# A change to a kernel

A Trainium2 kernel in raw Bass. Each change is traced through the code before it is run; then its result is given, and at the end why.

## The inputs

From the reference program:

~~~python
kernel_name = 'mk_adaln_d1_jaxref_r4_bd6188'
_drawn_inputs = setup_inputs
def setup_inputs(seed: int=0):
    np.random.seed(seed)
    _w = jnp.asarray
    def _L0_attn_setup():
        import jax, jax.numpy as jnp
        import numpy as np
        D_MODEL = 256
        N_HEADS = 16
        SEQ_LEN = 512
        BATCH = 4
        D_HEAD = D_MODEL // N_HEADS
        key = jax.random.key(seed)
        ks = jax.random.split(key, 5)
        s = 1.0 / np.sqrt(D_MODEL)
        x = jax.random.normal(ks[0], (BATCH, SEQ_LEN, D_MODEL), dtype=jnp.float32)
        W_qkv = jax.random.uniform(ks[1], (3 * D_MODEL, D_MODEL), jnp.float32, -s, s)
        b_qkv = jax.random.uniform(ks[2], (3 * D_MODEL,), jnp.float32, -s, s)
        W_o = jax.random.uniform(ks[3], (D_MODEL, D_MODEL), jnp.float32, -s, s)
        b_o = jax.random.uniform(ks[4], (D_MODEL,), jnp.float32, -s, s)
        return {'x': x, 'W_qkv': W_qkv, 'b_qkv': b_qkv, 'W_o': W_o, 'b_o': b_o}
    _L0_attn_in = _L0_attn_setup()
    def _L0_ffn_setup():
        import jax, jax.numpy as jnp
        import numpy as np
        D_MODEL, D_FF, N_EXPERTS, TOP_K = (256, 512, 8, 2)
        B, S = (2, 512)
        key = jax.random.key(seed)
        k1, k2, k3, k4 = jax.random.split(key, 4)
        scale = 0.02
        return {'x': jax.random.normal(k1, (B, S, D_MODEL), dtype=jnp.float32), 'gate_w': jax.random.normal(k2, (D_MODEL, N_EXPERTS), dtype=jnp.float32) * scale, 'w1': jax.random.normal(k3, (N_EXPERTS, D_MODEL, D_FF), dtype=jnp.float32) * scale, 'w2': jax.random.normal(k4, (N_EXPERTS, D_FF, D_MODEL), dtype=jnp.float32) * scale}
    _L0_ffn_in = _L0_ffn_setup()
    _L0_c = _w((lambda *s: np.random.randn(*s).astype(np.float32) * 0.05)(4, 256))
    _L0_wmod = _w((lambda *s: np.random.randn(*s).astype(np.float32) * 0.05)(256, 6 * 256) * 256 ** (-0.5))
    _d = {'L0_attn_x': _L0_attn_in['x'], 'L0_attn_W_qkv': _L0_attn_in['W_qkv'], 'L0_attn_b_qkv': _L0_attn_in['b_qkv'], 'L0_attn_W_o': _L0_attn_in['W_o'], 'L0_attn_b_o': _L0_attn_in['b_o'], 'L0_ffn_gate_w': _L0_ffn_in['gate_w'], 'L0_ffn_w1': _L0_ffn_in['w1'], 'L0_ffn_w2': _L0_ffn_in['w2'], 'L0_c': _L0_c, 'L0_wmod': _L0_wmod}
    _x0 = _d['L0_attn_x']
    _d['L0_attn_x'] = jax.random.normal(jax.random.fold_in(jax.random.key(seed), 1), (4, 1024, 256), dtype=_x0.dtype)
    del _x0
    return _d
def setup_inputs(seed=0):
    import zlib
    import numpy as np
    out = dict(_drawn_inputs(seed))
    spreads = {}
    factors = {'L0_attn_W_qkv': 7.467,
     'L0_attn_b_qkv': 8.0,
     'L0_attn_W_o': 5.903,
     'L0_attn_b_o': 21.513,
     'L0_ffn_gate_w': 4.912,
     'L0_ffn_w1': 4.274,
     'L0_ffn_w2': 4.233,
     'L0_c': 3.062,
     'L0_wmod': 3.011}
    for name, (base, spread) in spreads.items():
        noise = np.random.default_rng([zlib.crc32(name.encode()), seed]).standard_normal(out[name].shape)
        drawn = base * np.exp(spread * noise) if base else spread * noise
        out[name] = jnp.asarray(drawn.astype(out[name].dtype))
    for name, factor in factors.items():
        out[name] = (out[name] * factor).astype(out[name].dtype)
    return out
~~~

## The kernel

This version passes the check below. Parts that the changes do not touch are left out, as marked.

~~~python
import struct
from contextlib import ExitStack
import concourse.bass as bass
from concourse import mybir
F32 = mybir.dt.float32
FR = mybir.dt.float32r
BF16 = mybir.dt.bfloat16
I32 = mybir.dt.int32
U32 = mybir.dt.uint32
ACT = mybir.ActivationFunctionType
ALU = mybir.AluOpType
AX = mybir.AxisListType
B, T, D, H = 4, 1024, 256, 16
NT = T // 128
E, FF = 8, 512
NG = 4 * B
NEG = -1.0e30
EPS = 1e-5
# ... lines 19 to 25 stand in the diff
NA = -(-((B - 1) * T * 2 - E * 127) // 128)
NL = (B - 1) * T * 2 // 128 + E
PAIRS = (6, 16)
# ... lines 29 to 40 left out
LEAD = 34
# ... lines 42 to 47 stand in the diff
def maxima(g):
# ... lines 49 to 56 stand in the diff
    f, j, _ = SCORES[n]
    return j >= 4 * f
def schedule():
# ... lines 60 to 66 left out
    def place(w, k, parts):
        at.setdefault(NW * w + k, []).append(parts)
    def stats(b):
        return ([(min(n, 1), ("stat", b, n)) for n in range(NT)]
                + [(0.5, ("rstd", 1, b, n, 2)) for n in range(16)])
    def opening():
        def split(half):
# ... lines 74 to 85 stand in the diff
            parts.append((d, ("stat2", b, n)))
            d = 1 if n % pace == pace - 1 else 0
        parts += [(d if n == 0 else rest if n % (n4 if pace > 1 else 1) == 0 else 0, ("rstd", 2, b, n, 2)) for n in range(16)]
        return parts + [(1 if tp else wait, ("h2", b, tp)) for tp in range(4)] + [(1, ("h2st", b))]
    def recip(u, wait=11):
        return [(0, ("lsum", u)), (wait, ("recip", u)), (1, ("lrec", u)), (1, ("lrep", u))]
    def logits(b, tp, rest=0.5):
        return [(0, ("lgt", b, tp)), (1, ("lg", b, tp)), (rest, ("top", b, tp, 0)), (rest, ("top", b, tp, 1))]
    def route(s, rest, many=1):
        return [(0 if n % many else rest, ("route", s, n)) for n in range(NR)]
    def table(s, at, rest, late):
        steps, places = seg_tiles(s) * 2 // PAIRS[s], []
# ... lines 98 to 102 left out
    def combine(n):
        return [(0, ("comb", n)), (0.5, ("out_st", n))]
    def one(*step):
        return [(0, step)]
    nw = NW
# ... lines 108 to 113 stand in the diff
            for half in range(2):
                for k, step in zip((0, 1, 2.5, 3.5), (("norm", b, half, 0), ("norm", b, half, 1), ("tr", b, 0, half), ("tr", b, 1, half))):
# ... lines 116 to 120 left out
        for tp in range(4):
# ... lines 122 to 138 left out
        for tp, k in enumerate((20, 22, 23, 25)):
# ... lines 140 to 142 left out
        for tp in range(4):
            place(4 * b + 8, 9 + 2 * tp, logits(b, tp))
    place(NG - 3, 4, ln2(B - 2, 2, 2))
    for tp in range(4):
# ... lines 147 to 149 left out
    for k, parts in table(0, 12, 0.5, 2):
# ... lines 151 to 186 left out
        for f, n0, n1 in ((0, 0, 8), (1, 8, nw)):
# ... lines 188 to 210 left out
    def place(k, parts):
        at.setdefault(k, []).append(parts)
    place(0, recip(2 * B - 1, 1))
    place(4, one("div", 2 * B - 1))
    for tp in range(4):
        place(5 + tp, one("out", B - 1, tp))
    place(9, ln2(B - 1, 1, 4, 1, 6))
    for tp in range(4):
        place(15 + tp, logits(B - 1, tp, 0))
    place(20, route(1, 1, 2))
    for k, parts in table(1, 26, 1, 1):
# ... lines 222 to 253 left out
def seg_tiles(s):
# ... lines 255 to 261 stand in the diff
SIGNALS = {
    "warm": {},
    "clear": {},
    "mod": {"px": 1, "mod": 2},
# ... lines 266 to 273 left out
    "trd": {"px": 1, "mod": 1},
    "qka": {},
    "v": {"px": 1, "v": 1},
# ... lines 277 to 285 stand in the diff
    "score": {"st": 1, "exp": 1},
# ... lines 287 to 289 left out
    "recip": {"recip": 1},
# ... lines 291 to 297 stand in the diff
    "bias": {"gbo": lambda b, tp: int(tp == 0), "bias": 1},
# ... lines 299 to 318 left out
    "turnh": {"ft": 1, "hhi": 1, "hlo": 1},
# ... lines 320 to 334 stand in the diff
        self.sem, self.n, self.before, self.after = sem, 0, {}, {}
class Lane:
    def __init__(self, eng):
        self.eng, self.seen = eng, {}
    def wait_ge(self, sig, value):
        if value > self.seen.get(sig, 0):
            self.eng.wait_ge(sig.sem, value)
            self.seen[sig] = value
def adaln_block(nc, x, wqkvT, b_qk, b_v, woT, b_o, gate_w, w1, w2, cT, wmod, iota, out):
# ... lines 344 to 348 left out
    with ctx:
        ident = sb("ident", [128, 128])
        identb = sb("identb", [128, 128], BF16)
# ... lines 352 to 363 left out
        OM = sb("OM", [128, B * NT, E], BF16)
        CC = sb("CC", [128, 25, E])
        TI = sb("TI", [128, E], I32)
        TF = sb("TF", [128, 4, E])
        CU = [sb(f"CU{i}", [128, 4 + E]) for i in range(6)]
# ... lines 369 to 382 left out
        LOW = sb("LOW", [128, 128], BF16)
        ONE = sb("ONE", [128, 128], BF16)
        XN = sb("XN", [128, 4, D])
# ... lines 386 to 394 left out
        hT = sb("hT", [128, 2, T], F32, att)
        W = sb("W", [128, 2, 768], F32, att)
        SF = sb("SF", [128, 2, 512], F32, att)
        V = [sb("V0", [128, NT, H, 17], F32, att)]
        SP = sb("SP", [128, 3, 2, T], BF16, att)
        ZR = sb("ZR", [3, T], BF16, att)
        QK = sb("QK", [128, 3, 4, 2, T], BF16, att)
# ... lines 402 to 405 left out
        MK = sb("MK", [128, 512], BF16, att)
# ... lines 407 to 413 left out
        OP = sb("OP", [128, 2, T], F32, att)
        LP = sb("LP", [128, T], F32, att)
        LC = LP[:, 0:64]
        BVB = LP[:, 0:256].rearrange("p (c n) -> p c n", c=2)
        WO = sb("WO", [128, 2, D], F32, att)
        BQ = sb("BQ", [128, 4], F32, att)
        BV = sb("BV", [128, 2], F32, att)
        CS = sb("CS", [128, 2, B], F32, att)
        TM = sb("TM", [128, 2, D], F32, att)
        GBO = TM[:, 0, :]
        WM0 = LP[:, :].rearrange("p (k n) -> p k n", k=2)
        WM1 = OP
# ... lines 426 to 428 left out
        HOTS = [[sb("OLO0", [128, 2, PAIRS[0], 128], BF16, hot), sb("OHI0", [128, 2, PAIRS[0], NL], BF16, hot),
# ... lines 430 to 436 left out
        XT = sb("XT", [128, 2, 2, 2, 128], FR, ffn)
        HS = sb("HS", [128, 2, FF], F32, ffn)
# ... lines 439 to 444 left out
        YG = [sb(f"YG{i}", [128, 2, D], F32, end) for i in range(4)]
        XR = [sb(f"XR{i}", [128, D], F32, end) for i in range(4)]
# ... lines 447 to 454 left out
        last = ExitStack()
# ... lines 456 to 458 left out
        PX = ps("PX", [128, 512])
        pat = ExitStack()
        PS = [ps(f"PS{i}", [128, 512], pat) for i in range(3)]
        PM = [ps(f"PM{i}", [128, 512], pat) for i in range(3)]
        PO = ps("PO", [128, 512], pat)
        pat.close()
        pff = ExitStack()
        PHT = [ps(f"PHT{i}", [128, 4, 128], pff) for i in range(2)]
        PY = [ps("PY0", [128, 512], pff)]
        PXT = ps("PXT", [128, 4, 128], pff)
        PH = [ps(f"PH{i}", [128, 512], pff) for i in range(2)]
        PY.append(ps("PY1", [128, 512], pff))
# ... lines 471 to 477 stand in the diff
        H2D = nc.dram_tensor("H2D", [B * T, D], F32).ap()
        YT = nc.dram_tensor("YT", [EMPTY + B * T * 2, D], F32).ap()
        LR = nc.dram_tensor("LR", [2 * B, 8, T], F32).ap()
        order = schedule()
        names = dict.fromkeys(n for by in (FIRST, *SIGNALS.values()) for n in by)
        S = {n: Signal(ctx.enter_context(nc.semaphore(f"s_{n}"))) for n in names}
# ... lines 484 to 506 left out
        def after(name, *step):
            return S[name], S[name].after[step]
# ... lines 509 to 517 left out
        def turned(lane, b, half):
            if (b, half) == (0, 0):
                lane.wait_ge(*after("hT", "tr", 0, 0, 0))
                lane.wait_ge(*after("mod", "trd"))
            else:
                lane.wait_ge(*after("hT", "tr", b, 1, half))
# ... lines 524 to 531 left out
        def raw(e):
            if 4 <= e < 6:
                return G3R[:, 4 * (e - 4):4 * (e - 3), :]
# ... lines 535 to 544 stand in the diff
            return X2[b].rearrange("(t p) d -> p t d", p=128)
        def store_wait(lane, tiles):
            for t in range(tiles - 4, tiles):
                lane.wait_ge(*after(f"ys{t % 4}", "ystore", t))
        def yo_done(lane, t):
            lane.wait_ge(*after("yo_d" if t < NL else "yo_a", "down", t))
        def od_wait(lane, g):
            lane.wait_ge(*after(f"od{g % 2}", "od", g))
# ... lines 553 to 568 stand in the diff
                    if part == 2:
                        sub_done(sp, (u, which, n), "qk_lo")
# ... lines 571 to 578 stand in the diff
                    sp.wait_ge(*after("gt", "gates"))
# ... lines 580 to 585 left out
                elif kind == "rep":
                    g, half = a
                    r, u = slot_of(g), g // 2
                    if g >= 3:
                        sp.wait_ge(*after("st", "score", g - 3, len(SCORES) - 1, 1))
# ... lines 591 to 602 stand in the diff
                        eng.dma_start(WO[:, :, :], woT.rearrange("(k p) n -> p k n", p=128)).then_inc(S["ld_o"].sem, 16)
                    elif g == 1:
                        eng.dma_start(xt(2 * NT, 3 * NT), x[2].rearrange("(t p) d -> p t d", p=128)).then_inc(S["ld_x2"].sem, 16)
                        eng.dma_start(GW[:, :, :], gate_w.rearrange("(k p) n -> p k n", p=128)).then_inc(S["ld_gw"].sem, 16)
                        eng.dma_start(IO[:, :], iota.partition_broadcast(128)).then_inc(S["ld_io"].sem, 16)
# ... lines 608 to 631 stand in the diff
                        eng.dma_start(xt(3 * NT, 4 * NT), x[3].rearrange("(t p) d -> p t d", p=128)).then_inc(S["ld_x3"].sem, 16)
                elif kind == "od":
                    g = a[0]
                    b, gi = g // 4, g % 4
                    c, h0 = gi // 2, 4 * (gi % 2)
# ... lines 637 to 672 left out
                elif kind == "wload":
                    i, e = a
                    if i == 0:
# ... lines 676 to 678 left out
                        else:
                            sp.wait_ge(*after("px", "qk", 2 * B - 1, 1, 1))
# ... lines 681 to 688 stand in the diff
                        if e < 4:
# ... lines 690 to 698 left out
                elif kind == "gat":
# ... lines 700 to 707 left out
                                          ).then_inc(S["gbb"].sem, 16)
# ... lines 709 to 715 left out
                    eng.dma_start(XR[r][:, :], X2[b, 128 * (n % NT):128 * (n % NT) + 128, :]).then_inc(S[f"yg{r}"].sem, 16)
                    store_wait(sp, NL if n < 3 * NT else NF)
                    eng.dma_start(YG[r][:, :, :], YT[EMPTY + 256 * n:EMPTY + 256 + 256 * n, :].rearrange("(k p) d -> p k d", p=128)
# ... lines 719 to 725 stand in the diff
                sp.wait_ge(S[f"o{i}"], S[f"o{i}"].n)
# ... lines 727 to 733 stand in the diff
                    po.wait_ge(S[newest[0]], done[newest[0]])
                done[name] += 1
                newest[:] = [name]
# ... lines 737 to 766 left out
            for step in order:
# ... lines 768 to 773 left out
                    eng.tensor_tensor(q, q, SP[:, 0, which, half * 512:(half + 1) * 512], ALU.subtract).then_inc(S["sub_p"].sem, 1)
                elif kind == "qk_lo" and a[0] > 0:
                    u, which, half = a
                    sl = slice(half * 512, (half + 1) * 512)
                    po.wait_ge(*after("mid", *step))
                    turn("sub_p")
# ... lines 780 to 789 stand in the diff
                    if 2 * u + 3 < NG:
                        po.wait_ge(*after("cp", "cmax", 2 * u + 3, 2, 5))
                    turn("div_p")
                    eng.tensor_tensor(OP[:, u % 2, :], OP[:, u % 2, :], LP[:, :], ALU.mult).then_inc(S["div_p"].sem, 1)
# ... lines 794 to 798 left out
                    eng.tensor_tensor(buf, buf, GA[:, b:b + 1, :].broadcast_to([128, 2, D]), ALU.mult).then_inc(S["om"].sem, 1)
# ... lines 800 to 803 left out
                    eng.tensor_tensor(xs, xs, buf, ALU.add).then_inc(S["om"].sem, 1)
# ... lines 805 to 811 left out
                        eng.tensor_tensor(GBO, GA[:, b, :], BO[:, :], ALU.mult).then_inc(S["gbo"].sem, 1)
                    po.wait_ge(*after("norm", "norm", b, 1, 1))
                    turn("bias")
                    eng.tensor_tensor(xs, xs, GBO.unsqueeze(1).broadcast_to([128, 2, D]), ALU.add).then_inc(S["bias"].sem, 1)
# ... lines 816 to 820 left out
                    eng.tensor_tensor(xs, xs, CBB[:, b:b + 1, :].broadcast_to([128, 2, D]), ALU.mult).then_inc(S["h2"].sem, 1)
                    po.wait_ge(S["h2"], S["h2"].before[step] + 1)
                    turn("h2")
                    eng.tensor_tensor(xs, xs, SBB[:, b:b + 1, :].broadcast_to([128, 2, D]), ALU.add).then_inc(S["h2"].sem, 1)
# ... lines 825 to 834 left out
                                      ALU.mult).then_inc(S["both"].sem, 1)
# ... lines 836 to 847 left out
                elif kind == "ystore":
                    t = a[0]
                    yo_done(po, t)
# ... lines 851 to 870 stand in the diff
                    ac.wait_ge(*after("px", *step))
                    xn_free(ac, step)
                    eng.activation(XN[0:32, 0, 0:128], PX[0:32, 0:128], ACT.Copy).then_inc(S["gt"].sem, 1)
                elif kind == "root":
                    b, h = a
                    sl = slice(b * NT + 4 * (h == 1), (b + 1) * NT - 4 * (h == 0))
                    ac.wait_ge(*after("stat", "stat", b, 3 if h == 0 else NT - 1))
                    ac.wait_ge(S["cu0"], 1)
                    eng.activation(VE[:, sl], MV[:, sl, 1], ACT.Sqrt, bias=EP[:, 0:1]).then_inc(S["cs"].sem, 1)
                elif kind == "norm" and a != [0, 0, 1]:
# ... lines 881 to 883 left out
# ... lines 884 to 892 stand in the diff
                    ac.wait_ge(*after("mod", "mod"))
                    eng.activation(hT[:, k, half * 512:(half + 1) * 512], bank(step)[:, :], ACT.Identity, bias=MOD[:, k, b:b + 1],
                                   scale=MOD[:, 2 + k, b:b + 1]).then_inc(S["hT"].sem, 1)
# ... lines 896 to 902 left out
                elif kind == "qk" and a[0] > 0:
# ... lines 904 to 909 left out
                    eng.activation(SF[:, n % 2, :], bank(step)[:, :], ACT.Identity,
                                   bias=BQ[:, 2 * which + u % 2:2 * which + u % 2 + 1]).then_inc(S["sf"].sem, 1)
                elif kind == "qk_hi" and a[0] == 0:
                    u, which, half = a
                    ac.wait_ge(*after("px", "qk", *a))
                    ac.wait_ge(S["ld_bq"], 16)
                    eng.activation(SP[:, 0, which, half * 512:(half + 1) * 512], bank(("qk", *a))[:, :], ACT.Identity,
                                   bias=BQ[:, 2 * which:2 * which + 1]).then_inc(S["hi"].sem, 1)
# ... lines 918 to 924 stand in the diff
                    g, n, i = a
                    f, j, pair = SCORES[n]
                    c0, m = 128 * max(0, j - 4 * f), ring_s[step]
# ... lines 928 to 1013 left out
                    eng.activation(YG[r][:, 0, :], YG[r][:, 0, :], ACT.Copy, scale=TW[:, 0, n:n + 1]).then_inc(S["cmb_a"].sem, 1)
        def vector_program(eng):
# ... lines 1016 to 1022 left out
            def route(dv, step, s, part):
# ... lines 1024 to 1123 left out
                else:
                    eng.tensor_copy(DF[:, 1, js], DI[:, js]).then_inc(rt.sem, 1)
                    dv.wait_ge(rt, c + 1)
                    eng.scalar_tensor_tensor(out=DF[:, 0, js], in0=DF[:, 1, js], scalar=-128.0, in1=pairs[:, js], op0=ALU.mult,
# ... lines 1128 to 1135 stand in the diff
                    eng.memset(PO[:, :], 0.0).then_inc(S["po0"].sem, 1)
                    eng.memset(ZR[:, :], 0.0).then_inc(S["neg"].sem, 1)
                    eng.memset(TK[:, :, :], 0.0).then_inc(S["tok0"].sem, 1)
                    for i in range(6):
                        eng.memset(CU[i][:, 0:4], 0.0).then_inc(S["cu0"].sem, 1)
                elif kind == "mod":
                    dv.wait_ge(*after("px", *step))
                    eng.tensor_copy(MOD[:, 0:4, :].rearrange("p a b -> p (a b)"), PX[:, 0:4 * B]).then_inc(S["mod"].sem, 1)
                    dv.wait_ge(S["mod"], 1)
                    eng.tensor_scalar(MOD[:, 2:4, :], MOD[:, 2:4, :], 1.0, None, ALU.add).then_inc(S["mod"].sem, 1)
# ... lines 1146 to 1158 left out
                elif kind in ("stat", "stat2"):
# ... lines 1160 to 1166 stand in the diff
                    dv.wait_ge(S["stat"], c)
                    eng.bn_stats(BNS[:, k, :], xt(m, m + 1)[:, 0, :]).then_inc(S["stat"].sem, 1)
                    dv.wait_ge(S["stat"], c + 1)
                    eng.bn_aggr(MV[:, m, :], BNS[:, k, :]).then_inc(S["stat"].sem, 1)
                elif kind == "root":
                    (b, h), c = a, S["rstd"].before[step]
                    sl = slice(b * NT + 4 * (h == 1), (b + 1) * NT - 4 * (h == 0))
                    dv.wait_ge(*after("cs", *step))
                    eng.reciprocal(RS[:, sl], VE[:, sl]).then_inc(S["rstd"].sem, 1)
                    dv.wait_ge(S["rstd"], c + 1)
                    eng.scalar_tensor_tensor(out=RT[:, sl], in0=MV[:, sl, 0], scalar=-1.0, in1=RS[:, sl], op0=ALU.mult,
# ... lines 1178 to 1184 stand in the diff
                    dv.wait_ge(*after("px", *step))
                    dv.wait_ge(*after("mod", "mod"))
                    eng.tensor_scalar(hT[:, 1, 0:512], bank(step)[:, :], MOD[:, 3, 0:1], MOD[:, 1, 0:1], ALU.mult,
                                      ALU.add).then_inc(S["mod"].sem, 1)
                elif kind == "rstd":
                    turn, b, n, h = a
# ... lines 1191 to 1220 left out
                    eng.scalar_tensor_tensor(out=SF[:, n % 2, :], in0=bank(("qk", *a))[:, :], scalar=BQ[:, 2 * which:2 * which + 1],
                                             in1=SP[:, 0, which, half * 512:(half + 1) * 512], op0=ALU.add,
                                             op1=ALU.subtract).then_inc(S["sub_d"].sem, 1)
                elif kind == "qk_lo":
                    u, which, half = a
                    sl = slice(half * 512, (half + 1) * 512)
# ... lines 1227 to 1234 stand in the diff
                        eng.tensor_tensor(SP[:, 2, which, sl], q, SP[:, 1, which, sl], ALU.subtract).then_inc(S["sub_d"].sem, 1)
                elif kind == "bvb":
# ... lines 1237 to 1243 stand in the diff
                elif kind == "max":
                    g, n = a
                    h, qt, k0, k1, diag = maxima(g)[n]
# ... lines 1247 to 1313 left out
                    eng.tensor_tensor(xs, xs, CBB[:, b:b + 1, :].broadcast_to([128, 2, D]), ALU.mult).then_inc(S["h2"].sem, 1)
                    dv.wait_ge(S["h2"], S["h2"].before[step] + 1)
                    eng.tensor_tensor(xs, xs, SBB[:, b:b + 1, :].broadcast_to([128, 2, D]), ALU.add).then_inc(S["h2"].sem, 1)
# ... lines 1317 to 1428 left out
                elif kind == "comb":
                    n = a[0]
                    r, c, sem = gat_ring(n), S["comb"].before[step], S["comb"].sem
                    dv.wait_ge(*after("cmb_a", "comb", n))
                    eng.scalar_tensor_tensor(out=YG[r][:, 0, :], in0=YG[r][:, 1, :], scalar=TW[:, 1, n:n + 1], in1=YG[r][:, 0, :],
                                             op0=ALU.mult, op1=ALU.add).then_inc(sem, 1)
# ... lines 1435 to 1443 stand in the diff
            def expert_of(t):
# ... lines 1445 to 1461 left out
            for step in order:
# ... lines 1463 to 1480 left out
                elif kind == "tr":
# ... lines 1482 to 1485 left out
                    for j in range(4):
                        last = eng.transpose(bank(step)[:, j * 128:(j + 1) * 128], XN[:, j, k * 128:(k + 1) * 128], ident[:, :])
                    last.then_inc(S["px"].sem, 1)
                elif kind == "trd":
                    px_free(pe, step)
# ... lines 1491 to 1496 stand in the diff
                    turned(pe, b, tp // 2)
                    px_free(pe, step)
                    for j in range(2):
                        n = 2 * tp + j
                        for k in range(2):
                            last = eng.matmul(bank(step)[:, j * 256:(j + 1) * 256], hT[:, k, n * 128:(n + 1) * 128],
                                              W[:, k, 512:768], start=(k == 0), stop=(k == 1))
                    last.then_inc(S["px"].sem, 1)
                elif kind in ("qka", "qk"):
# ... lines 1506 to 1512 stand in the diff
                        eng.matmul(bank(step)[:, :], W[:, 0, col:col + 128], hT[:, 0, half * 512:(half + 1) * 512], start=True,
# ... lines 1514 to 1519 stand in the diff
                    pe.wait_ge(S["po0"], 1)
                    for n in range(2):
                        eng.matmul(PO[:, 0:384], identb[:, :], MK[:, 0:384], start=True, stop=True)
                elif kind == "max":
                    g, n = a
                    h, qt, k0, k1, _ = maxima(g)[n]
                    m, r = ring_m[step], slot_of(g)
                    if g == 0 and n < NM0:
# ... lines 1528 to 1542 stand in the diff
                    px_free(pe, step)
                    pe.wait_ge(*after("cp", "cmax", g, f, 5))
# ... lines 1545 to 1551 stand in the diff
                elif kind == "score":
                    g, n, i = a
                    f, j, pair = SCORES[n]
                    c0, m, r, h = 128 * max(0, j - 4 * f), ring_s[step], slot_of(g), 2 * pair + i
                    pe.wait_ge(*after("crow", "crow", g, 2 if g else 1) if g or f else after("crow_a", "crow", 0, 0))
                    if m >= 3:
# ... lines 1558 to 1565 stand in the diff
                                          skip_group_check=True)
                    last.then_inc(S["st"].sem, 1)
                elif kind == "pv":
                    g, f, j = a
                    c0 = 128 * max(0, j - 4 * f)
# ... lines 1571 to 1721 left out
~~~

## The check

Each version is built for the chip and then run in the instruction-level simulator with its race detector on. The run must end, and the outputs must be finite and agree with the reference within bounds. A version can fail by a data race, a semaphore race, a deadlock, NaN or inf, wrong values, a read of memory that it has not written, or a refusal by the build. The simulator fills memory that was never written with NaN and refuses most reads of bytes that still belong to an earlier tile. The race detector takes semaphore waits and drains, with what follows from them, as order. Queue order serves between TensorE's matmuls and transposes, except in the row-tile case below; on another engine it does not order a compute instruction's write after an earlier compute instruction's read, whatever the distance. It also counts as data races, when nothing orders them, two engines on one PSUM bank and 32-partition quadrant, reads included; two matmuls from different row tiles of one tiling mode into one bank and quadrant; and two Pool instructions in which different Q7 cores both read or both write the same 16 partitions, the cores being counted from each operand's start partition. A wait on an engine's compute instruction covers its earlier compute instructions. Most reads of SBUF or PSUM bytes last written under another tensor's name are refused, padding included.

## Change 1, to the kernel above

~~~diff
--- before.py
+++ after.py
@@ -19,7 +19,8 @@
 NW = 24
 LAG = 3
 TWO_MINUS_ONES = struct.unpack("<f", struct.pack("<I", 0xBF80BF80))[0]
-WARM = 16
+WARM = 9
+KR = 99
 SLOTS = 5
 SEGS = ((0, 3), (3, 4))
 NF = (B * T * 2 + E * 127) // 128
@@ -42,6 +43,7 @@
 CROW = 1.5
 AHEAD = (17, 5)
 MOD2_AT = -20
+V0_AT = -14
 NEXT_QK = (-32, -36, -29, -22)
 SD1_AT, REP2_AT = -9, -5
 SCORES = [(f, j, p) for f in range(2) for j in range(4 * f + 4) for p in range(2)]
@@ -49,8 +51,7 @@
     return MAXES_G if g else MAXES_0
 def ahead(g, f):
     return 0 if g else AHEAD[f]
-ROWS = [(which, n, part) for which, parts in enumerate(((0, 0, 0, 1, 1, 2), (0, 1, 2, 0, 1, 0)))
-        for part in range(3) for n in range(6) if parts[n] == part]
+ROWS = [(which, n, first, many) for which, firsts in enumerate(((0, 0, 0), (2, 1, 0))) for n, first, many in zip((5, 3, 0), firsts, (1, 2, 3))]
 def slot_of(g):
     return (g - (NG - 3)) % 3
 def is_cut(n):
@@ -74,12 +75,11 @@
             return [(kind, 0, which, half) for which in range(2) for kind in ("qk", "qk_hi", "qk_lo")]
         stat = [("stat", 0, n) for n in range(NT)]
         first, second = split(0), split(1)
-        steps = stat[:4] + [("root", 0, 0), ("norm", 0, 0, 0), ("norm", 0, 0, 1), stat[4], ("mod",), ("clear",), ("tr", 0, 0, 0), ("trd",)]
-        steps += stat[5:] + [first[0], ("root", 0, 1), *first[1:3], ("norm", 0, 1, 0), *first[3:], ("norm", 0, 1, 1)]
-        steps += [("v", 0, 0), ("v", 0, 1), ("sd", 0, 0), ("rep", 0, 0)]
+        steps = stat[:4] + [("root", 0, 0), ("norm", 0, 0, 0), ("norm", 0, 0, 1), ("mod",), ("tr", 0, 0, 0), ("trd",)]
+        steps += stat[4:] + [first[0], ("root", 0, 1), *first[1:3], ("norm", 0, 1, 0), *first[3:], ("norm", 0, 1, 1)]
+        steps += [("v", 0, 0), ("v", 0, 1), ("clear",), ("sd", 0, 0), ("rep", 0, 0)]
         steps += [("stat", 1, n) for n in range(NT)] + [("tr", 0, 0, 1), ("tr", 0, 1, 1)] + second
-        steps += [("v", 0, 2), ("v", 0, 3), ("sd", 0, 1), ("rep", 0, 1)]
-        return steps + [("root", 1, 2)]
+        return steps + [("sd", 0, 1), ("rep", 0, 1), ("root", 1, 2)]
     def ln2(b, wait=3, pace=1, rest=0.5, n4=4):
         parts, d = [(0, ("x2", b))], 0
         for n in range(NT):
@@ -108,6 +108,8 @@
     place(-3, 0, [(0, step) for step in opening()])
     for i in range(8):
         place(0, MOD2_AT + i, one("mod2", i))
+    for tp in (2, 3):
+        place(0, V0_AT + tp, one("v", 0, tp))
     for b in range(B):
         w = 4 * b - 3
         if b:
@@ -255,7 +257,6 @@
     return (SEGS[s][1] - SEGS[s][0]) * NT
 ROUTE = ((5, 1, 3, 3, 2, 4, 2, 4, 4, 4, 5), (5, 1, 4, 4, 4, 5, 2, 4, 4, 5, 6))
 NR = len(ROUTE[0])
-LATE = ()
 RING = 10
 def gat_ring(n):
     return n % RING if n < 3 * NT else RING + n - 3 * NT
@@ -277,9 +278,9 @@
     "qk": {"px": 1, "sf": lambda u, *_: int(u > 0)},
     "qk_hi": {"hi": 1, "sub_d": lambda u, *_: int(u == 0), "sub_p": lambda u, *_: int(u > 0)},
     "qk_lo": {"mid": 1, "sub_d": lambda u, *_: int(u == 0), "sub_p": lambda u, *_: int(u > 0)},
-    "sd": {"wm0": lambda u, half: 16 * ((u, half) == (0, 0)), "sd0": lambda u, half: 16 if (u, half) == (0, 0) else 32, "sd1": 32, "sd2": 32},
-    "rep": {"rep_a": lambda g, half: 192 * (half == 0),
-            **{f"rep{i}": (lambda g, half, i=i: (208 if g >= 3 else 192) * (slot_of(g) == i and half > 0)) for i in range(3)}},
+    "sd": {"sd0": 48, "sd1": 48},
+    "rep": {"rep_a": lambda g, half: 96 * (half == 0),
+            **{f"rep{i}": (lambda g, half, i=i: (112 if g >= 3 else 96) * (slot_of(g) == i and half > 0)) for i in range(3)}},
     "max": {"m": 1, "mx": 1},
     "cmax": {"cp": 1},
     "crow": {"px": 1, "ct": 1, "cd": 16, "crow_a": lambda g, f: 16 * (f == 0), "crow": lambda g, f: 16 * (f > 0)},
@@ -291,7 +292,7 @@
     "lrec": {"lsum": 16},
     "lrep": {"lrep": 128},
     "div": {"div_d": lambda u: int(u == 6), "div_p": lambda u: int(u != 6)},
-    "bvb": {"bvb": 2},
+    "bvb": {"bvo": 2},
     "bvo": {"px": 1, "bvo": 0},
     "boa": {"bvo": 1},
     "out": {"px": 1, "oa": 1, "om": 2},
@@ -320,15 +321,15 @@
     "down": {"fy": 1, "yo_d": lambda t: int(t < NL), "yo_a": lambda t: int(t >= NL)},
     "ystore": {f"ys{i}": (lambda t, i=i: 16 * (t % 4 == i)) for i in range(4)},
     "gat": {f"yg{i}": (lambda n, i=i: 32 * (gat_ring(n) == i)) for i in range(RING + NT)},
-    "comb": {"cmb_a": 1, "comb": 2, "cmb_d": lambda n: int(n not in LATE), "cmb_p": lambda n: int(n in LATE)},
+    "comb": {"cmb_a": 1, "comb": 2, "cmb_d": 1},
     "out_st": {f"o{i}": (lambda n, i=i: 16 * (gat_ring(n) == i)) for i in range(RING + NT)},
 }
-FIRST = {"c0": 16, "gbb": 16 * B, "wm0": 16, "wm1": 16, "ld_xa": 16, "ld_x0": 16, "ld_x1": 16, "ld_x2": 16, "ld_x3": 16, "ld_w": 16, "ld_bq": 16, "ld_o": 48, "ld_gw": 16,
-         "ld_io": 32, "const": 13, "tok0": 1, "cu0": 7, "neg": 3, "neg_p": 4, "cs": 1, "po0": 1}
+FIRST = {"c0": 16, "gbb": 16 * B, "wm0": 16, "wm1": 16, "ld_xa": 32, "ld_x0": 16, "ld_x1": 16, "ld_x2": 16, "ld_x3": 16, "ld_w": 16, "ld_bq": 16, "ld_o": 48, "ld_gw": 16,
+         "ld_io": 32, "const": 13, "tok0": 1, "cu0": 7, "neg": 33, "neg_p": 2, "cs": 1, "po0": 1}
 PX_READER = {"mod": ("mod", 1), "mod2": ("mod2", 1), "gates": ("gt", 1), "tr": ("hT", 1), "trd": ("mod", 1), "v": ("v", 1), "qk": ("sf", 1),
              "crow": ("ct", 1), "bvo": ("bvo", 1), "out": ("oa", 1), "lgt": ("h2t", 1), "lg": ("lg", 1), "route": ("route", 1), "tok": ("tok", 1)}
 EARLY = {("tr", 0, 0, 0): 0, ("trd",): 1, ("qk", 0, 0, 0): 3, ("qk", 0, 1, 0): 4, ("tr", 0, 0, 1): 2, ("tr", 0, 1, 1): 5,
-         ("qk", 0, 0, 1): 0, ("qk", 0, 1, 1): 1, ("v", 0, 0): 3, ("v", 0, 1): 4, ("v", 0, 2): 5, ("v", 0, 3): 2}
+         ("qk", 0, 0, 1): 0, ("qk", 0, 1, 1): 1, ("v", 0, 0): 3, ("v", 0, 1): 4}
 XN_LAST = {"tr": "px", "gates": "gd", "out": "om", "lg": "px"}
 class Signal:
     def __init__(self, sem):
@@ -471,7 +472,7 @@
         pff.close()
         CD = nc.dram_tensor("CD", [NG, 96, 128], BF16).ap()
         CDH = nc.dram_tensor("CDH", [2, 48, 128], BF16).ap()
-        SD = nc.dram_tensor("SD", [2 * B, 3, 2, 128, T], BF16).ap()
+        SD = nc.dram_tensor("SD", [2 * B, 2, 3, 16, 8, T], BF16).ap()
         LD = nc.dram_tensor("LD", [2 * B, 8, T], F32).ap()
         GD = nc.dram_tensor("GD", [32, 128], F32).ap()
         X2 = nc.dram_tensor("X2", [B, T, D], F32).ap()
@@ -535,10 +536,8 @@
             return XN[:, :, :] if e == 6 else W2L[:, e].bitcast(F32)
         def sub_done(lane, key, stage):
             lane.wait_ge(*after("sub_d" if key[0] == 0 else "sub_p", stage, *key))
-        def sd_done(lane, u, part, half=2):
-            lane.wait_ge(*after(f"sd{part}", "sd", u, half if u else min(half, 1)))
-            if u == 0 and part == 0:
-                lane.wait_ge(*after("wm0", "sd", 0, 0))
+        def sd_done(lane, u, which, half=2):
+            lane.wait_ge(*after(f"sd{which}", "sd", u, half if u else min(half, 1)))
         def xt(n0, n1):
             return XA[:, n0:n1, :] if n0 < (B - 1) * NT else XB[:, n0 - (B - 1) * NT:n1 - (B - 1) * NT, :]
         def x2_tiles(b):
@@ -553,16 +552,19 @@
         def sync_program(eng):
             sp = Lane(eng)
             wm = wmod.rearrange("(k p) n -> p k n", p=128)
-            for half, name in enumerate(("ld_xa", "ld_x0")):
-                eng.dma_start(xt(4 * half, 4 * half + 4),
-                              x[0, 512 * half:512 * half + 512].rearrange("(t p) d -> p t d", p=128)).then_inc(S[name].sem, 16)
+            for n0, many, name in ((0, 2, "ld_xa"), (2, 2, "ld_xa"), (4, 4, "ld_x0")):
+                eng.dma_start(xt(n0, n0 + many),
+                              x[0, 128 * n0:128 * (n0 + many)].rearrange("(t p) d -> p t d", p=128)).then_inc(S[name].sem, 16)
+                if name == "ld_xa" and n0:
+                    eng.dma_start(WM0[:, :, :], wm[:, :, 0:512]).then_inc(S["wm0"].sem, 16)
             eng.dma_start(BQ[:, :], b_qk).then_inc(S["ld_bq"].sem, 16)
+            sp.wait_ge(S["ld_w"], 16)
             eng.dma_start(xt(NT, 2 * NT), x[1].rearrange("(t p) d -> p t d", p=128)).then_inc(S["ld_x1"].sem, 16)
-            def copy_row(g, half, which, n, part):
-                u, r, r0 = g // 2, slot_of(g), 64 * (g % 2)
+            def copy_rows(g, half, which, n, first, many):
+                u, r, h0 = g // 2, slot_of(g), 4 * (g % 2)
                 sl = slice(512 * (half == 1), T - 512 * (half == 0))
-                eng.dma_start(QK[16 * n:16 * n + 16, r, :, which, sl],
-                              SD[u, part, which, r0:r0 + 64, sl].rearrange("(h r) t -> r h t", r=16)
+                eng.dma_start(QK[16 * n:16 * (n + many), r, :, which, sl],
+                              SD[u, which, first:first + many, :, h0:h0 + 4, sl].rearrange("s r h t -> (s r) h t")
                               ).then_inc(S["rep_a" if half == 0 else f"rep{r}"].sem, 16)
             def store(u, half, part, which):
                 for n in ((half,) if half < 2 else (0, 1)):
@@ -571,8 +573,9 @@
                     else:
                         sp.wait_ge(*after(("hi", "mid")[part], ("qk_hi", "qk_lo")[part], u, which, n))
                 sl = slice(512 * (half == 1), T - 512 * (half == 0))
-                name = "wm0" if (u, half, part, which) == (0, 0, 0, 0) else f"sd{part}"
-                eng.dma_start(SD[u, part, which, :, sl], SP[:, part, which, sl]).then_inc(S[name].sem, 16)
+                place = 2 - part if which else part
+                eng.dma_start(SD[u, which, place, :, :, sl].rearrange("r h t -> h r t"), SP[:, part, which, sl]
+                              ).then_inc(S[f"sd{which}"].sem, 16)
             for step in order:
                 kind, *a = step
                 if kind == "gates":
@@ -591,12 +594,16 @@
                     if g == 1:
                         sp.wait_ge(*after(f"rep{slot_of(0)}", "rep", 0, 1))
                     if g >= 3:
-                        sp.wait_ge(S["neg"], 3)
+                        sp.wait_ge(S["neg"], 33)
                         eng.dma_start(QK[96:99, r, :, 0, :], ZR[:, :].unsqueeze(1).broadcast_to([3, 4, T])
                                       ).then_inc(S[f"rep{r}"].sem, 16)
-                    for which, n, part in sorted(ROWS[3:], key=lambda row: row[2]) if (g, half) == (0, 0) else ROWS:
-                        sd_done(sp, u, part, half)
-                        copy_row(g, half, which, n, part)
+                    for which, n, first, many in ROWS:
+                        sd_done(sp, u, which, half)
+                        copy_rows(g, half, which, n, first, many)
+                    if (g, half) == (0, 0):
+                        sp.wait_ge(S["neg_p"], 2)
+                        for i in (1, 2):
+                            eng.dma_start(QK[96:KR, slot_of(i), :, :, :], QK[96:KR, slot_of(0), :, :, :]).then_inc(S["neg"].sem, 16)
                     if (g, half) == (0, 1):
                         eng.dma_start(BV[:, :], b_v).then_inc(S["ld_o"].sem, 16)
                         eng.dma_start(BO[:, :], b_o.partition_broadcast(128)).then_inc(S["ld_o"].sem, 16)
@@ -608,24 +615,15 @@
                         eng.dma_start(PI[:, :], iota.rearrange("(p o) -> p o", o=1)).then_inc(S["ld_io"].sem, 16)
                 elif kind == "sd":
                     u, half = a
-                    if (u, half) == (0, 0):
-                        for part, which in ((0, 0), (1, 0), (0, 1), (2, 0)):
-                            store(0, 0, part, which)
-                        sp.wait_ge(*after("wm0", "sd", 0, 0))
-                        for which, n, part in ROWS[:3]:
-                            copy_row(0, 0, which, n, part)
-                        for part in (1, 2):
-                            store(0, 0, part, 1)
-                    else:
-                        for part in range(3):
-                            for which in range(2):
-                                store(u, half, part, which)
+                    for part, which in ((0, 0), (1, 0), (0, 1), (2, 0), (1, 1), (2, 1)):
+                        store(u, half, part, which)
                 elif kind == "crow":
                     g, f = a
                     sp.wait_ge(*after("ct", "crow", g, f))
                     n, cd = (96, CD[g]) if f == 2 else (48, CDH[f])
                     eng.dma_start(cd, CT[0:n, g % 2 if g else f, :]).then_inc(S["cd"].sem, 16)
                     sp.wait_ge(*after("cd", "crow", g, f))
+                    sp.wait_ge(S["neg"], 33)
                     eng.dma_start(QK[96:99, slot_of(g), :, 0, 512 * (f == 1):T - 512 * (f == 0)],
                                   cd.rearrange("(s h q) n -> s h (q n)", s=3, h=4)).then_inc(S["crow" if f else "crow_a"].sem, 16)
                     if (g, f) == (0, 1):
@@ -681,8 +679,8 @@
                             sp.wait_ge(*after("px", "v", B - 1, 3))
                             sub_done(sp, (2 * B - 1, 1, 1), "qk_lo")
                             sp.wait_ge(*after("pv", "pv", NG - 5, 1, 7))
-                            for part in range(3):
-                                sd_done(sp, 2 * B - 1, part)
+                            for which in range(2):
+                                sd_done(sp, 2 * B - 1, which)
                             sp.wait_ge(*after(f"rep{slot_of(NG - 1)}", "rep", NG - 1, 2))
                         eng.dma_start(W1L[:, e, :, :].bitcast(F32), w1[e].rearrange("(k p) f -> p k f", p=128)).then_inc(S[f"w0{e}"].sem, 16)
                     else:
@@ -719,7 +717,7 @@
                                   ).then_inc(S[f"yg{r}"].sem, 16)
                 elif kind == "out_st":
                     n = a[0]
-                    sp.wait_ge(*after("cmb_p" if n in LATE else "cmb_d", "comb", n))
+                    sp.wait_ge(*after("cmb_d", "comb", n))
                     eng.dma_start(out[n // NT, 128 * (n % NT):128 * (n % NT) + 128, :], XR[gat_ring(n)][:, :]
                                   ).then_inc(S[f"o{gat_ring(n)}"].sem, 16)
             for i in range(RING + NT):
@@ -727,7 +725,7 @@
         def gpsimd_program(eng):
             po = Lane(eng)
             const = S["const"].sem
-            done = {n: 0 for n in ("const", "sub_p", "neg_p", "gbo", "div_p", "om", "bias", "h2", "both", "cmb_p")}
+            done = {n: 0 for n in ("const", "sub_p", "neg_p", "gbo", "div_p", "om", "bias", "h2", "both")}
             newest = []
             def turn(name):
                 if newest:
@@ -780,10 +778,10 @@
                     eng.tensor_tensor(SP[:, 2, which, sl], SF[:, ring_sf[u, which, half] % 2, :], SP[:, 1, which, sl],
                                       ALU.subtract).then_inc(S["sub_p"].sem, 1)
                 elif kind == "clear":
-                    for g in (1, 2):
-                        for which, value in ((0, 0.0), (1, TWO_MINUS_ONES)):
-                            turn("neg_p")
-                            eng.memset(QK[96:128, slot_of(g), :, which, :].bitcast(F32), value).then_inc(S["neg_p"].sem, 1)
+                    po.wait_ge(*after("mod", "trd"))
+                    for which, value in ((0, 0.0), (1, TWO_MINUS_ONES)):
+                        turn("neg_p")
+                        eng.memset(QK[96:KR, slot_of(0), :, which, :].bitcast(F32), value).then_inc(S["neg_p"].sem, 1)
                 elif kind == "div" and a[0] != 6:
                     u = a[0]
                     po.wait_ge(*after("lrep", "lrep", u))
@@ -851,20 +849,12 @@
                     eng.indirect_dma_start(
                         YT, bass.IndirectOffsetOnAxis(ap=ROW[:, t:t + 1], axis=0), YO[:, t % 4, :], None,
                         bounds_check=EMPTY - 1 + B * T * 2, oob_is_err=True).then_inc(S[f"ys{t % 4}"].sem, 16)
-                elif kind == "comb" and a[0] in LATE:
-                    n = a[0]
-                    r = gat_ring(n)
-                    po.wait_ge(*after("comb", "comb", n))
-                    turn("cmb_p")
-                    eng.tensor_tensor(XR[r][:, :], YG[r][:, 0, :], XR[r][:, :], ALU.add).then_inc(S["cmb_p"].sem, 1)
         def scalar_program(eng):
             ac = Lane(eng)
             eng.dma_start(CS[:, :, :], cT.rearrange("(k p) b -> p k b", p=128)).then_inc(S["c0"].sem, 16)
-            eng.dma_start(WM0[:, :, :], wmod.rearrange("(k p) n -> p k n", p=128)[:, :, 0:512]).then_inc(S["wm0"].sem, 16)
-            eng.dma_start(W[:, :, :], wqkvT.rearrange("(k p) n -> p k n", p=128)).then_inc(S["ld_w"].sem, 16)
-            eng.dma_start(WM1[:, :, :], wmod.rearrange("(k p) n -> p k n", p=128)[:, :, 512:1536]).then_inc(S["wm1"].sem, 16)
             ac.wait_ge(S["c0"], 16)
             eng.activation(CS[:, :, :], CS[:, :, :], ACT.Silu).then_inc(S["cs"].sem, 1)
+            eng.dma_start(W[:, :, :], wqkvT.rearrange("(k p) n -> p k n", p=128)).then_inc(S["ld_w"].sem, 16)
             for step in order:
                 kind, *a = step
                 if kind == "gates":
@@ -884,9 +874,12 @@
                     else:
                         ac.wait_ge(*after("rstd", "root", b, 2 if b else half))
                     xn_free(ac, step)
-                    for n in range(b * NT + 4 * half + 2 * i, b * NT + 4 * half + 2 * i + 2):
+                    n0 = b * NT + 4 * half + 2 * i
+                    for n in range(n0, n0 + (1 if a == [0, 0, 0] else 2)):
                         eng.activation(XN[:, n % 4, :], xt(n, n + 1)[:, 0, :], ACT.Identity, bias=RT[:, n:n + 1],
                                        scale=RS[:, n:n + 1]).then_inc(S["norm"].sem, 1)
+                elif kind == "trd":
+                    eng.dma_start(WM1[:, :, :], wmod.rearrange("(k p) n -> p k n", p=128)[:, :, 512:1536]).then_inc(S["wm1"].sem, 16)
                 elif kind == "tr":
                     b, k, half = a
                     ac.wait_ge(*after("px", *step))
@@ -918,7 +911,7 @@
                 elif kind == "qk_hi":
                     u, which, half = a
                     ac.wait_ge(*after("sf", "qk", u, which, half))
-                    sd_done(ac, u - 1, 0)
+                    sd_done(ac, u - 1, which)
                     eng.activation(SP[:, 0, which, half * 512:(half + 1) * 512], SF[:, ring_sf[u, which, half] % 2, :],
                                    ACT.Copy).then_inc(S["hi"].sem, 1)
                 elif kind == "score":
@@ -1128,8 +1121,6 @@
                                              op1=ALU.add).then_inc(rt.sem, 1)
                     passed(dv, s, (4, 5, 6) if s == 0 else (4, 5, 6, 7), c + 2)
             eng.memset(EP[:, :], EPS).then_inc(S["cu0"].sem, 1)
-            eng.memset(QK[96:128, slot_of(0), :, 0, :].bitcast(F32), 0.0).then_inc(S["neg"].sem, 1)
-            eng.memset(QK[96:128, slot_of(0), :, 1, :].bitcast(F32), TWO_MINUS_ONES).then_inc(S["neg"].sem, 1)
             for step in order:
                 kind, *a = step
                 if kind == "clear":
@@ -1160,7 +1151,7 @@
                     b, n = a
                     m, k, c = b * NT + n, n % 2, S["stat"].before[step]
                     if kind == "stat":
-                        dv.wait_ge(S["ld_xa" if m < 4 else f"ld_x{b}"], 16)
+                        dv.wait_ge(S["ld_xa" if m < 4 else f"ld_x{b}"], 32 if 2 <= m < 4 else 16)
                     else:
                         dv.wait_ge(*after("om", "out", b, 3))
                         dv.wait_ge(*after("norm", "norm", b, 1, 1))
@@ -1178,7 +1169,7 @@
                                              op1=ALU.mult).then_inc(S["rstd"].sem, 1)
                 elif kind == "norm" and a == [0, 0, 1]:
                     dv.wait_ge(*after("rstd", "root", 0, 0))
-                    for n in (2, 3):
+                    for n in (1, 2, 3):
                         eng.tensor_scalar(XN[:, n, :], xt(n, n + 1)[:, 0, :], RS[:, n:n + 1], RT[:, n:n + 1], ALU.mult,
                                           ALU.add).then_inc(S["norm"].sem, 1)
                 elif kind == "trd":
@@ -1227,8 +1218,7 @@
                     q = SF[:, ring_sf[u, which, half] % 2, :]
                     sub_done(dv, (u, which, half), "qk_hi")
                     if u > 0:
-                        sd_done(dv, u - 1, 1)
-                        sd_done(dv, u - 1, 2)
+                        sd_done(dv, u - 1, which)
                     eng.tensor_copy(SP[:, 1, which, sl], q).then_inc(S["mid"].sem, 1)
                     if u == 0:
                         dv.wait_ge(*after("mid", *step))
@@ -1237,7 +1227,7 @@
                     dv.wait_ge(S["ld_o"], 48)
                     dv.wait_ge(*after("px", "mod"))
                     for c in range(2):
-                        eng.tensor_copy(BVB[:, c, :], BV[:, c:c + 1].broadcast_to([128, 128])).then_inc(S["bvb"].sem, 1)
+                        eng.tensor_copy(BVB[:, c, :], BV[:, c:c + 1].broadcast_to([128, 128])).then_inc(S["bvo"].sem, 1)
                 elif kind == "boa":
                     dv.wait_ge(*after("px", "bvo"))
                     eng.tensor_tensor(BO[:, :], PX[:, 0:D], BO[:, :], ALU.add).then_inc(S["bvo"].sem, 1)
@@ -1435,9 +1425,8 @@
                     dv.wait_ge(S["comb"], c + 1)
                     dv.wait_ge(S["gbb"], 16 * B)
                     eng.tensor_tensor(YG[r][:, 0, :], YG[r][:, 0, :], GB[:, n // NT, :], ALU.mult).then_inc(sem, 1)
-                    if n not in LATE:
-                        dv.wait_ge(S["comb"], c + 2)
-                        eng.tensor_tensor(XR[r][:, :], YG[r][:, 0, :], XR[r][:, :], ALU.add).then_inc(S["cmb_d"].sem, 1)
+                    dv.wait_ge(S["comb"], c + 2)
+                    eng.tensor_tensor(XR[r][:, :], YG[r][:, 0, :], XR[r][:, :], ALU.add).then_inc(S["cmb_d"].sem, 1)
         def tensor_program(eng):
             pe = Lane(eng)
             expert = {}
@@ -1491,6 +1480,8 @@
                     for j in range(4):
                         last = eng.transpose(bank(step)[:, j * 128:(j + 1) * 128], XN[:, j, 128:256], ident[:, :])
                     last.then_inc(S["px"].sem, 1)
+                    for n in range(3):
+                        eng.matmul(PM[2][:, :], identb[:, :], MK[:, :], start=True, stop=True)
                 elif kind == "v":
                     b, tp = a
                     pe.wait_ge(S["ld_w"], 16)
@@ -1506,7 +1497,7 @@
                     u, which, half = a
                     col = which * 256 + u % 2 * 128
                     pe.wait_ge(S["ld_w"], 16)
-                    turned(pe, u // 2, half)
+                    pe.wait_ge(*after("hT", "tr", u // 2, 0, half))
                     step = ("qk", *a)
                     px_free(pe, step)
                     if kind == "qka" or u != 1:
@@ -1514,6 +1505,7 @@
                                    stop=False)
                     if kind == "qka":
                         continue
+                    turned(pe, u // 2, half)
                     eng.matmul(bank(step)[:, :], W[:, 1, col:col + 128], hT[:, 1, half * 512:(half + 1) * 512], start=False,
                                stop=True).then_inc(S["px"].sem, 1)
                 elif kind == "warm":
@@ -1528,15 +1520,15 @@
                         pe.wait_ge(*after("rep_a", "rep", 0, 0))
                     else:
                         pe.wait_ge(*after(f"rep{r}", "rep", g, 2 if g else 1))
-                    pe.wait_ge(S["neg"], 2)
+                    pe.wait_ge(S["neg_p"], 2)
                     if g > 0:
-                        pe.wait_ge(S["neg_p"], 4)
+                        pe.wait_ge(S["neg"], 33)
                     if m >= 3:
                         pe.wait_ge(S["mx"], m - 2)
                     else:
                         bank_free(pe, m)
-                    eng.matmul(PM[m % 3][:, 0:128 * (k1 - k0)], QK[:, r, h, 0, qt * 128:(qt + 1) * 128],
-                               QK[:, r, h, 1, k0 * 128:k1 * 128], start=True, stop=True).then_inc(S["m"].sem, 1)
+                    eng.matmul(PM[m % 3][:, 0:128 * (k1 - k0)], QK[0:KR, r, h, 0, qt * 128:(qt + 1) * 128],
+                               QK[0:KR, r, h, 1, k0 * 128:k1 * 128], start=True, stop=True).then_inc(S["m"].sem, 1)
                 elif kind == "crow":
                     g, f = a
                     n, cp = (96, CP) if f == 2 else (48, CPH[:, f])
@@ -1545,7 +1537,7 @@
                     eng.transpose(PX[:, :].bitcast(BF16)[0:n, 0:128], cp.rearrange("p s h q -> p (s h q)") if f < 2 else
                                   cp[:, :, :, :].rearrange("p s h q -> p (s h q)"), identb[:, :]).then_inc(S["px"].sem, 1)
                 elif kind == "bvo":
-                    pe.wait_ge(*after("bvb", "bvb"))
+                    pe.wait_ge(*after("bvo", "bvb"))
                     px_free(pe, step)
                     eng.matmul(PX[:, 0:D], BVB[:, 0, :], WO[:, 0, :], start=True, stop=False)
                     eng.matmul(PX[:, 0:D], BVB[:, 1, :], WO[:, 1, :], start=False, stop=True).then_inc(S["px"].sem, 1)
@@ -1558,8 +1550,8 @@
                         pe.wait_ge(S["exp"], m - 2)
                     else:
                         bank_free(pe, 3 + m)
-                    last = eng.matmul(PS[m % 3][:, c0:512], QK[:, r, h, 1, j * 128:(j + 1) * 128],
-                                      QK[:, r, h, 0, 512 * f + c0:512 * f + 512], start=True, stop=True)
+                    last = eng.matmul(PS[m % 3][:, c0:512], QK[0:KR, r, h, 1, j * 128:(j + 1) * 128],
+                                      QK[0:KR, r, h, 0, 512 * f + c0:512 * f + 512], start=True, stop=True)
                     if is_cut(n):
                         pe.wait_ge(S["const"], 8)
                         last = eng.matmul(PS[m % 3][:, c0:c0 + 128], identb[:, :], MT[:, :], start=False, stop=True,
~~~

### Trace

1. Diff in order.
- `WARM` 9, `KR` 99, `V0_AT`; `ROWS` becomes 6 block copies.
- The opening is reordered; `("v",0,2)` and `("v",0,3)` move to positions -12 and -11 and leave `EARLY`.
- `LATE` and `cmb_p` go.
- Counts change: `sd0`/`sd1` 48, `rep_a` 96, `rep{i}` 96 or 112, `bvb` counts on `bvo`, `ld_xa` 32, `neg` 33, `neg_p` 2.
- `SD` takes a new layout, with `store` and `copy_rows`.
- SP splits the x load into three and issues WM0; ACT issues W after Silu and WM1 at `trd`.
- The clear memsets move to Pool on rows 96:99 of one slot, and DMAs copy them to the other slots.
- `norm` splits 1/3; `trd` gains three matmuls into `PM[2]`; `qk` waits later for its second half.
- Max and score contract over `0:KR`.

2. `ROWS`. For which 0: n=5 from place 0, n=3..4 from places 0,1, n=0..2 from places 0,1,2. For which 1: n=5 from place 2, n=3..4 from 1,2, n=0..2 from 0,1,2. With `place = 2 - part if which else part`, the products by n are (0,2), (1,1), (2,0), (0,1), (1,0), (0,0). The old set was (0,0), (0,1), (0,2), (1,0), (1,1), (2,0), so the same six products are summed.

3. SD layout. `SP` partition is 16h+r by the old `"(h r) t -> r h t"`. The store writes `[r, h]` through `"r h t -> h r t"`, an 8x16xT destination walked in partition order, and `h0 = 4 * (g % 2)` selects four heads. The bytes agree. The store's two sides have different ranks, [8,16,n] and [128,n], with equal element counts; the Trainium skill does not say that a builder refuses this. Nothing printed decides it.

4. Counts of `sd` and `rep`. Six stores, three per `which`, give 48 on each semaphore per call. Unit 0: after half 0 the value is 48, after half 1 it is 96. `sd_done(sp, 0, which, 0)` waits for 48. Could half 1's stores fill it? `rep` (0,0) waits for both semaphores on SP before `("sd",0,1)` issues anything, so only half 0 can supply 48. Rep sends 6 x 16 = 96, plus 16 for ZR at g >= 3, giving 112. These agree.

5. Rows 96..98. slot_of(0) = (-13)%3 = 2, slot_of(1) = 0, slot_of(2) = 1. Pool memsets slot 2 twice (`neg_p` 2); SP waits `neg_p` 2, then two DMAs fill slots 0 and 1 (32), and the ZR memset adds 1, so `neg` is 33. Every wait on `neg` is for 33, which only all three can meet. Is the copy's read of slot 2 overrun by `crow`? `sp.wait_ge(S["neg"], 33)` stands before the crow write. PE waits `neg_p` 2 at g=0 and `neg` 33 at g>0. Nothing reads rows 99..127 in max or score now: `QK[0:KR, ...]` stops at 99.

6. `bvb` on `bvo`. DVE adds 2, then `boa` adds 1 to reach 3. PE waits `after("bvo","bvb")` = 2. The reader entry `"bvo": ("bvo", 1)` counted from `before` gives 3, which is what `boa` produces. One engine increments, in order. The code of `px_free` is not printed.

7. `PM[2]` in `trd`. Bank 2's next user is `("tr",0,0,1)`, also TensorE, and its reader waits on a later `px`, which covers the three matmuls. The wait for MK stands in unseen lines. With `("v",0,2)` gone from `EARLY`, those steps use PX with reader `v`.

8. `norm`. ACT does tile 0, DVE does tiles 1, 2, 3; four increments in total as before, and each reads `RT` and `RS` after root. `qk` waits `("tr",b,0,half)` before k=0 and `turned` before k=1, matching the operand each matmul reads.

9. Queues at the start. ACT: CS load, wait `c0`, Silu, W, later WM1. SP waits `ld_w` 16 before x1, and W depends on nothing from SP, so no cycle. WM0 and WM1 have their own semaphores.

10. The x load. SP issues
`for n0, many, name in ((0, 2, "ld_xa"), (2, 2, "ld_xa"), (4, 4, "ld_x0"))`
each with `.then_inc(S[name].sem, 16)`. DMA A fills tiles 0,1 and DMA B fills tiles 2,3; both add 16 to `ld_xa`, and no wait stands between them. DVE's first `stat`, m=0, waits
`dv.wait_ge(S["ld_xa" if m < 4 else f"ld_x{b}"], 32 if 2 <= m < 4 else 16)`
so 16 for m=0 and m=1, and 32 for m=2 and m=3.

11. Does 16 prove that A landed? The value comes from A's 16 or B's 16, or from a mixture of the engines' single increments. The Trainium skill, on the DMA page, states that two in-flight DMAs sharing a semaphore let the first wait pass before the first has fully landed, and that completion is not FIFO per issuing engine. Issue order on SP therefore closes nothing. Could another line order it? DVE's earlier work is the EP memset and hidden setup; nothing printed makes DVE wait for all 32 before tile 0. `bn_stats(BNS[:, k, :], xt(m, m + 1)...)` for m=0 can read XA while A is still writing it.

12. Is it like the passing code's waits? There the loads of x had `ld_xa` and `ld_x0` apart, and the first SD store was even counted on `wm0` so that a partial wait had its own semaphore; `ld_o` is waited at its total of 48. The intermediate wait at 16 on two unordered DMAs is new here.

13. Remaining places. `comb` without `LATE` leaves the DVE add as it was with an empty tuple, and `cmb_d` counts 1 each. `sd_done(dv, u - 1, which)` covers parts 1 and 2 of that `which`, since `sd{which}` counts all three parts. ACT's `sd_done(ac, u - 1, which)` covers part 0 likewise.

14. Weighing. The count changes and the layout close. The one open place is met at the kernel's first vector statistic, on every schedule: a wait for 16 on `ld_xa` that either of two unordered DMA increments can meet. The same place could be reported as a data race on XA, but the ambiguous wait is the more direct form. The forecast is a semaphore race. The residual doubt is whether the simulator treats two DMAs of one queue as ordered.

Verdict before the run: it fails with a semaphore race (chance of passing: 21 in 100).

### Result

The version failed with a semaphore race.

~~~text
SemaphoreRace: DVE (I-4710) waits for semaphore $104 s_ld_xa >= 16, which can be met by SP (I-52) (incremented it to 16) and also by SP (I-53) (incremented it to 32): on hardware the wait may pass after either.
~~~

## Trying a fix

Steps 10 and 11 found this fault. The message's I-52 and I-53 are the loads of tiles 0,1 and 2,3 on SP, and DVE's I-4710 is the first `stat`, waiting `s_ld_xa` for 16. The second load needs its own count, so the early start on tiles 0,1 survives.

~~~diff
--- before.py
+++ after.py
@@ -325,5 +325,5 @@
     "out_st": {f"o{i}": (lambda n, i=i: 16 * (gat_ring(n) == i)) for i in range(RING + NT)},
 }
-FIRST = {"c0": 16, "gbb": 16 * B, "wm0": 16, "wm1": 16, "ld_xa": 32, "ld_x0": 16, "ld_x1": 16, "ld_x2": 16, "ld_x3": 16, "ld_w": 16, "ld_bq": 16, "ld_o": 48, "ld_gw": 16,
+FIRST = {"c0": 16, "gbb": 16 * B, "wm0": 16, "wm1": 16, "ld_xa": 16, "ld_xb": 16, "ld_x0": 16, "ld_x1": 16, "ld_x2": 16, "ld_x3": 16, "ld_w": 16, "ld_bq": 16, "ld_o": 48, "ld_gw": 16,
          "ld_io": 32, "const": 13, "tok0": 1, "cu0": 7, "neg": 33, "neg_p": 2, "cs": 1, "po0": 1}
 PX_READER = {"mod": ("mod", 1), "mod2": ("mod2", 1), "gates": ("gt", 1), "tr": ("hT", 1), "trd": ("mod", 1), "v": ("v", 1), "qk": ("sf", 1),
@@ -553,8 +553,8 @@
             sp = Lane(eng)
             wm = wmod.rearrange("(k p) n -> p k n", p=128)
-            for n0, many, name in ((0, 2, "ld_xa"), (2, 2, "ld_xa"), (4, 4, "ld_x0")):
+            for n0, many, name in ((0, 2, "ld_xa"), (2, 2, "ld_xb"), (4, 4, "ld_x0")):
                 eng.dma_start(xt(n0, n0 + many),
                               x[0, 128 * n0:128 * (n0 + many)].rearrange("(t p) d -> p t d", p=128)).then_inc(S[name].sem, 16)
-                if name == "ld_xa" and n0:
+                if name == "ld_xb":
                     eng.dma_start(WM0[:, :, :], wm[:, :, 0:512]).then_inc(S["wm0"].sem, 16)
             eng.dma_start(BQ[:, :], b_qk).then_inc(S["ld_bq"].sem, 16)
@@ -1152,5 +1152,5 @@
                     m, k, c = b * NT + n, n % 2, S["stat"].before[step]
                     if kind == "stat":
-                        dv.wait_ge(S["ld_xa" if m < 4 else f"ld_x{b}"], 32 if 2 <= m < 4 else 16)
+                        dv.wait_ge(S["ld_xa" if m < 2 else "ld_xb" if m < 4 else f"ld_x{b}"], 16)
                     else:
                         dv.wait_ge(*after("om", "out", b, 3))
~~~

Each of the three loads of `x[0]` now counts alone to 16 on its own semaphore, so no wait can be met by another load. WM0 still follows the second load. One semaphore is added where the change dropped `sd2`, `bvb` and `cmb_p`. The remaining risk is a second fault behind the first, in the `QK` row copies, the three matmuls into `PM[2]` or a left-out wait; the traced counts make a pass likelier. Chance of passing: 77 in 100.

The patched version passed the check.

The run confirms that the patch cures the fault: each of the first two loads counts alone to 16, and `bn_stats` on tiles 0,1 still need not wait for tiles 2,3. No part of the change is given up and no wait is added; the WM0 load keeps its place. The remaining risks named in the forecast did not show. The hunks were not tested singly, and the patched version was not run on a chip.

## Why change 1 failed

For a wait for at least a count of DMA increments, an increment that the wait did not count is safe only if it is ordered after the wait or after the increments that the wait counted. The second load's was ordered after neither.

The Trainium skill's DMA page ("Why a DMA increments its semaphore by 16 and not by 1") asks for one semaphore per in-flight slot. Before the change, one DMA loaded tiles 0 to 3 and alone counted on `ld_xa`. On a chip `bn_stats` for tile 0 could read stale XA; the page reports stale partitions measured on trn2 for this pattern.

The trace in hindsight. The trace's forecast was right, and steps 10 and 11 decided it. Step 12 is wrong on one point: of the SD stores only the first counted on `wm0`, but the removed lines show the WM0 load counting there too, so that semaphore was not its own. SP waited `after("wm0", "sd", 0, 0)` before it copied the first three rows; the purpose is inferred. The patched version keeps the unequal ranks that step 3 left open, and it builds and passes. The message settles step 14's doubt for this wait: the increments of these two DMAs issued by SP are not taken as ordered. Steps 6 and 7 rested partly on unprinted `px_free` and MK lines.

To carry over. When several DMAs count on one semaphore, as after a load is split, check that every wait on it is for the total of all that can be in flight. A wait for a partial sum needs its own semaphore, or an order that puts the increments it does not count after that wait or after the increments it counts.
